# A change to a kernel

A Trainium2 kernel in raw Bass. Each change is traced through the code before it is run; then its result is given, and at the end why.

## The inputs

From the reference program:

~~~python
kernel_name = 'mk_conv_seq_d2_conv_nchw1024_r2_ce673d'
~~~

The reference program's inputs, by name, type and shape:

~~~text
x: float32 [32, 512, 14, 14]
L0_conv_w1: float32 [128, 512, 1, 1]
L0_conv_b1: float32 [128]
L0_conv_g1: float32 [128]
L0_conv_be1: float32 [128]
L0_conv_w2: float32 [128, 128, 3, 3]
L0_conv_b2: float32 [128]
L0_conv_g2: float32 [128]
L0_conv_be2: float32 [128]
L0_conv_w3: float32 [512, 128, 1, 1]
L0_conv_b3: float32 [512]
L0_conv_g3: float32 [512]
L0_conv_be3: float32 [512]
L0_conv_residual_scale: float32 [1]
L1_conv_w1: float32 [128, 512, 1, 1]
L1_conv_w2: float32 [128, 128, 3, 3]
L1_conv_w3: float32 [512, 128, 1, 1]
L1_conv_bias1b: float32 [1]
L1_conv_bias2a: float32 [1]
L1_conv_bias2b: float32 [1]
L1_conv_bias3a: float32 [1]
L1_conv_bias3b: float32 [1]
L1_conv_rscale: float32 [1]
L1_conv_rbias: float32 [1]
~~~

## The kernel

This version passes the check below. Parts that the changes do not touch are left out, as marked.

~~~python
from contextlib import ExitStack
import concourse.bass as bass
from concourse import mybir
F32 = mybir.dt.float32
F32R = mybir.dt.float32r
BF16 = mybir.dt.bfloat16
ALU = mybir.AluOpType
ACT = mybir.ActivationFunctionType
AXIS = mybir.AxisListType
P = 128
IMAGES, CHANNELS, H, W = 32, 512, 14, 14
CT = CHANNELS // P
QI = 4
Q = IMAGES // QI
U = 2 * Q
RW = QI * W
HALF = H // 2
N = HALF * RW
NQ = 2 * N
TAPS = 9
U3 = 12
WT = CT + TAPS + CT
BANK = 512
BANKS = 8
EPS = 1e-5
TINY = 1e-30
COUNT = float(IMAGES * H * W)
XQ = 4
XS = 4
CHUNKS = Q * NQ // P
BATCHES = -(-CHUNKS // 4)
B1, G1, BE1, B2, G2, BE2, B3, G3, BE3, NPAR = 0, 1, 2, 3, 4, 5, 6, 10, 14, 18
RES_SCALE, RSCALE, RBIAS, BIAS1B, BIAS2A, BIAS2B, BIAS3A, BIAS3B, NSC = 0, 1, 2, 3, 4, 5, 6, 7, 8
def build(nc, x_in, w0_in, w1_in, par_in, scal_in, out):
    with ExitStack() as ctx:
# ... lines 36 to 41 left out
        XB = 4 * CT * N
# ... lines 43 to 51 left out
        def place(name, shape, dtype, offset):
            return nc.alloc_sbuf_tensor_at(name, shape, dtype, offset=offset)
# ... lines 54 to 58 left out
        VB = 4 * 4 * N
        VK = ("vf", "vh")
        v0f, v0l, v0h = ([place(f"{n}0_{b}", [P, 4, N], d, work_at + (2 * b + k) * VB) for b in range(2)]
                         for n, d, k in (("vf", F32, 0), ("vl", F32R, 0), ("vh", F32R, 1)))
        PB = 4 * 2 * (HALF + 1) * RW
# ... lines 64 to 74 left out
        xh = place("xh", [P, CT, NQ], F32R, work_at)
        xl = place("xl", [P, CT, NQ], F32R, work_at + 2 * XB)
        t1p = a1p[0]
        v_at = work_at + 4 * XB + PB
        v_places = (v_at, y_at)
        vf, vl, vh = ([place(f"{n}1_{b}", [P, 4, N], d, v_places[b] + k * VB) for b in range(2)]
                      for n, d, k in (("vf", F32, 0), ("vl", F32R, 0), ("vh", F32R, 1)))
        t2_at = v_at + 2 * VB
        t2f = place("t2f", [P, NQ], F32, t2_at)
        t2h = place("t2h", [P, NQ], F32R, t2_at + 4 * NQ)
        t2l = place("t2l", [P, NQ], F32R, t2_at + 8 * NQ)
        a2h = place("a2h", [P, NQ], F32R, t2_at + 12 * NQ)
        a2l = place("a2l", [P, NQ], F32R, t2_at + 16 * NQ)
        assert t2_at + 20 * NQ <= work_at + 56896 and raw3_at + 4 * (CT + 3) * P <= t2_at + 12 * NQ
        def halves(name, n, offset):
            return (place(name + "h", [P, n, P], F32R, offset), place(name + "l", [P, n, P], F32R, offset + 4 * n * P))
        wa0, wa1 = halves("wa0", CT, wa_at), halves("wa1", CT, wa_at)
        wu0, wu1 = halves("wu0", U3, wu_at), halves("wu1", U3, wu_at)
        wc, wd = halves("wc", CT, wc_at), halves("wd", CT, wd_at)
# ... lines 94 to 102 left out
        par, scal = small("par", NPAR), small("scal", NSC)
# ... lines 104 to 114 left out
        bias_t1, bias_t2, bias_y = small("bias_t1", 1), small("bias_t2", 1), small("bias_y", 1)
# ... lines 116 to 118 left out
        ps = ctx.enter_context(nc.psum_tensor("ps", [P, BANKS, BANK], F32))
        def sem(name):
            return ctx.enter_context(nc.semaphore(name))
# ... lines 122 to 125 left out
        out_stored = sem("out_stored")
# ... lines 127 to 131 left out
        wch_ready, wcl_ready, wdh_ready, wah_ready, wb_ready = (
            sem(n) for n in ("wch_ready", "wcl_ready", "wdh_ready", "wah_ready", "wb_ready"))
# ... lines 134 to 136 left out
        var_ready, std_ready, bn_ready, mean_ready = (sem(n) for n in ("var_ready", "std_ready", "bn_ready", "mean_ready"))
        a1_ready, v0_ready, v0h_ready, v0l_ready, conv2_done = (
            sem(n) for n in ("a1_ready", "v0_ready", "v0h_ready", "v0l_ready", "conv2_done"))
# ... lines 140 to 143 left out
        hh_ready, smat_ready, t_done, z_ready, q_done, m3_done = (
            sem(n) for n in ("hh_ready", "smat_ready", "t_done", "z_ready", "q_done", "m3_done"))
        a2h_ready, a2l_ready, a_done, s_ready, x1_ready = (
            sem(n) for n in ("a2h_ready", "a2l_ready", "a_done", "s_ready", "x1_ready"))
        xh_ready, xl_ready, b_done, t1_ready, v_ready = (
            sem(n) for n in ("xh_ready", "xl_ready", "b_done", "t1_ready", "v_ready"))
        vh_ready, vl_ready, m_done, ta_ready, tb_ready = (
            sem(n) for n in ("vh_ready", "vl_ready", "m_done", "ta_ready", "tb_ready"))
        t2_ready, t2h_ready, t2l_ready, d_done, sum_ready, y_ready = (
            sem(n) for n in ("t2_ready", "t2h_ready", "t2l_ready", "d_done", "sum_ready", "y_ready"))
        block = ctx.enter_context(nc.Block())
        def y_unit(u):
            return y[:, u // 2, (u % 2) * N:(u % 2 + 1) * N]
        def x_quad(q, c):
            return x[:, 2 * q:2 * q + 2, c, :]
        def flat(ap):
            return ap.rearrange("p a b -> p (a b)")
        def pair(ap):
            return ap.rearrange("p (k n) -> p k n", k=2)
        def padded(buf):
            return buf[:, :, :]
        def even_odd(buf):
            return buf[:, 0, 0:N], buf[:, 1, RW:RW + N]
        def into_padded(buf):
            start = flat(buf[:, :, :])
            step = (HALF + 1) * RW + RW
            return bass.AP(tensor=start.tensor, offset=start.offset, ap=[list(start.ap[0]), [step, 2], [1, N]])
        POOL_RELU = (2, 4, 6)
        ACT_RELU = tuple(q for q in range(Q) if q not in POOL_RELU)
        def quads_of(batch):
            return min((4 * batch + 4) * P - 1, CHUNKS * P - 1) // NQ + 1
        def chunks(batch):
            return range(4 * batch, min(4 * batch + 4, CHUNKS))
        def slot_a(q, c):
            return 2 * (c % 2) if q < 3 else 0
        def slot_d(q, c):
            return 2 * (c % 2) if q >= Q - 3 else 2
        @block.sync
        def _(sync):
            def load_x(u):
                sync.dma_start(x[:, u, :, :], x_in[:, u, :, :]).then_inc(x_loaded[u % XQ], 16)
            sync.dma_start(raw[:, 0:CT], w0_in[:, 0:CT]).then_inc(w0_loaded, 16)
            for c in range(CT):
                sync.dma_start(x[:, 0, c, :], x_in[:, 0, c, :]).then_inc(x0_loaded[c], 16)
            for u in range(1, XQ):
                load_x(u)
            sync.dma_start(raw[:, CT:CT + TAPS], w0_in[:, CT:CT + TAPS]).then_inc(w0u_loaded, 16)
            for c in range(CT):
                sync.wait_ge(x0_loaded[c], 16)
            load_x(XQ)
            for u in range(XQ + 1, U):
                sync.wait_ge(x_loaded[u % XQ], 16 * ((u - 1) // XQ if u % XQ == 0 else u // XQ))
                load_x(u)
            sync.wait_ge(xl0_ready, U - 2)
            sync.wait_ge(conv1_done, U)
            sync.dma_start(raw3[:, :, :], w0_in[:, CT + TAPS:WT]).then_inc(w03_loaded, 16)
            sync.dma_start(raw1[:, :, :], w1_in).then_inc(w1_loaded, 16)
            for q in range(Q):
                if q < Q - 1:
                    sync.wait_ge(y_ready, 2 * q + 2)
                    sync.dma_start(out[:, 2 * q:2 * q + 2, :, :], x[:, 2 * q:2 * q + 2, :, :]).then_inc(out_stored, 16)
                else:
                    for c in range(CT):
                        sync.wait_ge(y_ready, 2 * q + c + 1)
                        sync.dma_start(out[:, 2 * q:2 * q + 2, c, :], x_quad(q, c)).then_inc(out_stored, 16)
            sync.wait_ge(out_stored, 16 * (Q - 1 + CT))
        @block.gpsimd
        def _(pool):
            steps = [0]
            def chain(instruction):
                steps[0] += 1
                instruction.then_inc(pool_done, 1)
                pool.wait_ge(pool_done, steps[0])
            def split_low(low, full, high):
                return nc.gpsimd.tensor_tensor(low, full, high.bitcast(F32), ALU.subtract)
            pool.wait_ge(conv1_done, U)
# ... lines 220 to 246 left out
        def _(act):
# ... lines 248 to 258 left out
            def evacuate1(u):
                act.wait_ge(conv1_done, u + 1)
                nc.scalar.activation(y_unit(u), ps[:, u % XS, 0:N], ACT.Copy).then_inc(y1_ready, 1)
# ... lines 262 to 279 left out
            def square_root(n, w=1):
                act.wait_ge(var_ready, n)
                nc.scalar.activation(std[:, 0:w], var_eps[:, 0:w], ACT.Sqrt).then_inc(std_ready, 1)
# ... lines 283 to 350 left out
            def high_a2(q):
                if q in POOL_RELU:
                    act.wait_ge(a2_pool, POOL_RELU.index(q) + 1)
                else:
                    act.wait_ge(a2_act, ACT_RELU.index(q) + 1)
                if q > 0:
                    act.wait_ge(a_done, CT * q)
                nc.scalar.activation(a2h[:, :], y[:, q, :], ACT.Copy).then_inc(a2h_ready, 1)
            act.wait_ge(moments_done, BATCHES)
            nc.scalar.activation(hh[:, :], ps[:, 4, 0:P], ACT.Copy).then_inc(hh_ready, 1)
            high_a2(0)
            square_root(3, CT)
            act.wait_ge(bn_ready, 3)
            def relu1(q, c):
                act.wait_ge(s_ready, CT * q + c + 1)
                nc.scalar.activation(x_quad(q, c), x_quad(q, c), ACT.Relu, bias=shift3[:, c:c + 1]).then_inc(x1_ready, 1)
            def high_x(q, k):
                act.wait_ge(x1_ready, CT * q + 2 * k + 2)
                if q > 0:
                    act.wait_ge(b_done, q)
                part = slice(2 * k, 2 * k + 2)
                nc.scalar.activation(xh[:, part, :].rearrange("p c (u n) -> p c u n", u=2),
                                     x[:, 2 * q:2 * q + 2, part, :].rearrange("p u c n -> p c u n"), ACT.Copy).then_inc(xh_ready, 1)
            def fill_t1(q):
                act.wait_ge(b_done, q + 1)
                if q > 0:
                    act.wait_ge(v_ready, 2 * q)
                nc.scalar.activation(into_padded(t1p), ps[:, 0:2, 0:N], ACT.Identity, bias=bias_t1[:, 0:1]).then_inc(t1_ready, 1)
            def high_v(q, k):
                act.wait_ge(v_ready, 2 * q + k + 1)
                part = slice(2 * k, 2 * k + 2)
                nc.scalar.activation(vh[q % 2][:, part, :], vf[q % 2][:, part, :], ACT.Copy).then_inc(vh_ready, 1)
            def evacuate_m(q):
                act.wait_ge(m_done, 4 * q + 2)
                if q > 0:
                    act.wait_ge(t2l_ready, q)
                nc.scalar.activation(t2f[:, N:NQ], ps[:, 4, 0:N], ACT.Copy, scale=-1.0)
                nc.scalar.activation(t2f[:, 0:N], ps[:, 5, 0:N], ACT.Copy).then_inc(ta_ready, 1)
            def high_t2(q):
                act.wait_ge(t2_ready, q + 1)
                if q > 0:
                    act.wait_ge(d_done, CT * q)
                nc.scalar.activation(t2h[:, :], t2f[:, :], ACT.Identity, bias=bias_t2[:, 0:1]).then_inc(t2h_ready, 1)
            def finish(q, k):
                act.wait_ge(sum_ready, CT * q + CT)
                unit = x[:, 2 * q + k, :, :]
                nc.scalar.activation(unit, unit, ACT.Relu, bias=bias_y[:, 0:1]).then_inc(y_ready, 1)
            def finish_last(c):
                act.wait_ge(sum_ready, CT * (Q - 1) + c + 1)
                nc.scalar.activation(x_quad(Q - 1, c), x_quad(Q - 1, c), ACT.Relu, bias=bias_y[:, 0:1]).then_inc(y_ready, 1)
            for t in range(-3, Q + 1):
                if 0 <= t + 1 < Q:
                    fill_t1(t + 1)
                    high_v(t + 1, 0)
                    high_v(t + 1, 1)
                if t + 3 < Q:
                    relu1(t + 3, 0)
                if 0 <= t + 2 < Q:
                    high_x(t + 2, 0)
                if 0 <= t < Q:
                    evacuate_m(t)
                if t + 3 < Q:
                    relu1(t + 3, 1)
                if 0 <= t + 2 < Q:
                    high_x(t + 2, 1)
                if 0 <= t - 2 < Q - 1:
                    finish(t - 2, 0)
                if t + 3 < Q:
                    relu1(t + 3, 2)
                if 0 <= t - 2 < Q - 1:
                    finish(t - 2, 1)
                if t + 3 < Q:
                    relu1(t + 3, 3)
                if t + 4 < Q:
                    high_a2(t + 4)
                if 0 <= t < Q:
                    high_t2(t)
            for c in range(CT):
                finish_last(c)
        @block.vector
        def _(dve):
            steps = [0]
# ... lines 433 to 438 left out
            dve.wait_ge(w1h_ready, 1)
            nc.vector.tensor_tensor(wa0[1][:, :, :], raw[:, 0:CT], wa0[0][:, :, :].bitcast(F32), ALU.subtract).then_inc(w1l_ready, 1)
            def split_low(u):
                dve.wait_ge(xh0_ready, u)
# ... lines 443 to 489 left out
            def col(c, w=1):
                return par[:, c:c + w]
# ... lines 492 to 515 left out
            def twice(ap):
                return ap.unsqueeze(1).broadcast_to([P, 2, N])
# ... lines 518 to 540 left out
            def sc(c):
                return scal[:, c:c + 1]
# ... lines 543 to 589 left out
            chain(nc.vector.reduce_sum(amean[:, :], asum[:, :], AXIS.X))
            nc.vector.tensor_scalar(amean[:, :], amean[:, :], 1.0 / COUNT, None, ALU.mult).then_inc(asum_ready, 1)
            dve.wait_ge(hh_ready, 1)
            nc.vector.scalar_tensor_tensor(smat[:, :], ps[:, 4, P:2 * P], 2.0, hh[:, :], ALU.mult, ALU.add).then_inc(smat_ready, 1)
            def low_a2(q):
                dve.wait_ge(a2h_ready, q + 1)
                if q > 0:
                    dve.wait_ge(a_done, CT * q)
                nc.vector.tensor_tensor(a2l[:, :], y[:, q, :], a2h[:, :].bitcast(F32), ALU.subtract).then_inc(a2l_ready, 1)
            low_a2(0)
            dve.wait_ge(t_done, 1)
            nc.vector.tensor_tensor(z[:, :], ps[:, 5, :], flat(raw3[:, :, :]), ALU.mult).then_inc(z_ready, 1)
            dve.wait_ge(m3_done, 1)
            chain(nc.vector.tensor_copy(mean3[:, :], ps[:, 6, 0:CT]))
            nc.vector.tensor_tensor(square3[:, :], mean3[:, :], mean3[:, :], ALU.mult)
            chain(nc.vector.tensor_tensor(mean3[:, :], mean3[:, :], col(B3, CT), ALU.add))
            nc.vector.tensor_tensor(mean_off[:, :], mean3[:, :], col(B3, CT), ALU.subtract).then_inc(mean_ready, 1)
            dve.wait_ge(mean_ready, 3)
            dve.wait_ge(q_done, 1)
# ... lines 609 to 611 left out
            def sum1(q, c):
                dve.wait_ge(a_done, CT * q + c + 1)
                bank = slot_a(q, c)
                nc.vector.scalar_tensor_tensor(x_quad(q, c), ps[:, bank:bank + 2, 0:N], scale3[:, c:c + 1], x_quad(q, c),
                                               ALU.mult, ALU.add).then_inc(s_ready, 1)
            def low_x(q, c):
                dve.wait_ge(xh_ready, 2 * q + c // 2 + 1)
                nc.vector.tensor_tensor(pair(xl[:, c, :]), x_quad(q, c), pair(xh[:, c, :]).bitcast(F32), ALU.subtract).then_inc(xl_ready, 1)
            def v_sums(q, k):
                if k == 0:
                    dve.wait_ge(t1_ready, q + 1)
                    if q >= 2:
                        dve.wait_ge(m_done, 4 * (q - 1))
                    if q == 0:
                        dve.wait_ge(wb_ready, 3)
                transform(vf[q % 2], t1p, k, v_ready)
            def v_low(q, k):
                dve.wait_ge(vh_ready, 2 * q + k + 1)
                part = slice(2 * k, 2 * k + 2)
                nc.vector.tensor_tensor(vl[q % 2][:, part, :], vf[q % 2][:, part, :], vh[q % 2][:, part, :].bitcast(F32),
                                        ALU.subtract).then_inc(vl_ready, 1)
            def t2_sum(q):
                dve.wait_ge(m_done, 4 * q + 3)
                dve.wait_ge(ta_ready, q + 1)
                nc.vector.scalar_tensor_tensor(pair(t2f[:, :]), twice(ps[:, 6, 0:N]), 0.5, pair(t2f[:, :]), ALU.mult, ALU.add).then_inc(tb_ready, 1)
            def t2_last(q):
                dve.wait_ge(m_done, 4 * q + 4)
                dve.wait_ge(tb_ready, q + 1)
                nc.vector.scalar_tensor_tensor(t2f[:, 0:N], ps[:, 7, 0:N], 0.5, t2f[:, 0:N], ALU.mult, ALU.add)
                nc.vector.scalar_tensor_tensor(t2f[:, N:NQ], ps[:, 7, 0:N], -0.5, t2f[:, N:NQ], ALU.mult, ALU.add).then_inc(t2_ready, 1)
            def low_t2(q):
                dve.wait_ge(t2h_ready, q + 1)
                nc.vector.scalar_tensor_tensor(t2l[:, :], t2f[:, :], bias_t2[:, 0:1], t2h[:, :].bitcast(F32), ALU.add, ALU.subtract).then_inc(t2l_ready, 1)
            def sum2(q, c):
                dve.wait_ge(d_done, CT * q + c + 1)
                bank = slot_d(q, c)
                nc.vector.scalar_tensor_tensor(x_quad(q, c), ps[:, bank:bank + 2, 0:N], scal[:, RSCALE:RSCALE + 1], x_quad(q, c),
                                               ALU.mult, ALU.add).then_inc(sum_ready, 1)
            for t in range(-3, Q + 1):
                a, b, v, m, d = t + 3 < Q, 0 <= t + 2 < Q, 0 <= t + 1 < Q, 0 <= t < Q, 0 <= t - 1 < Q
                if d:
                    low_t2(t - 1)
                if v:
                    v_sums(t + 1, 0)
                    v_sums(t + 1, 1)
                if a:
                    sum1(t + 3, 0)
                if d:
                    sum2(t - 1, 0)
                if v:
                    v_low(t + 1, 0)
                    v_low(t + 1, 1)
                if a:
                    sum1(t + 3, 1)
                if d:
                    sum2(t - 1, 1)
                if b:
                    low_x(t + 2, 0)
                if m:
                    t2_sum(t)
                if a:
                    sum1(t + 3, 2)
                if d:
                    sum2(t - 1, 2)
                if b:
                    low_x(t + 2, 1)
                if m:
                    t2_last(t)
                if a:
                    sum1(t + 3, 3)
                if b:
                    low_x(t + 2, 2)
                if d:
                    sum2(t - 1, 3)
                if b:
                    low_x(t + 2, 3)
                if t + 4 < Q:
                    low_a2(t + 4)
        @block.tensor
        def _(pe):
            def keep_warm(count, bank):
                for _ in range(count):
                    nc.tensor.matmul(ps[:, bank, 0:N], warm[:, 0:P], warm[:, :], start=True, stop=True)
            def three(bank, w, t, h, l, start, stop):
                for i, (a, v) in enumerate(((w[0], h), (w[0], l), (w[1], h))):
                    last = nc.tensor.matmul(ps[:, bank, 0:N], a[:, t, :], v, start=start and i == 0, stop=stop and i == 2)
                return last
            def by_tile(bank, split, ready):
                for c in range(CT):
                    pe.wait_ge(ready, c + 1)
# ... lines 702 to 719 left out
            WINDOW = (1, 0, 2)
            def by_row(ap):
                return ap.rearrange("p (j w) -> p j w", w=RW)
            def window(bank, wu, k, dw, part, v, start, stop):
                a, b = max(1 - dw, 0) * QI, max(dw - 1, 0) * QI
                return nc.tensor.matmul(by_row(ps[:, bank, 0:N])[:, :, a:RW - b], wu[part][:, TILE[k] + dw, :], by_row(v[:, k, :])[:, :, b:RW - a],
                                        start=start, stop=stop)
            TILE = (3, 0, 6, 9)
            def product(bank, wu, k, h, l):
                for i, dw in enumerate(WINDOW):
                    for j, (part, v) in enumerate(((0, h), (0, l), (1, h))):
                        last = window(bank + k, wu, k, dw, part, v, i + j == 0, i + j == 4)
                return last
            pe.wait_ge(u0l_ready, 1)
            pe.wait_ge(v0h_ready, 1)
# ... lines 735 to 739 left out
            for k in range(2):
                for dw in WINDOW:
                    last = window(k, wu0, k, dw, 0, v0l[0], False, dw == WINDOW[-1])
                last.then_inc(conv2_done, 1)
            pe.wait_ge(u0l_ready, 2)
            for q in range(Q):
                for k in range(0 if q > 0 else 2, 4):
                    pe.wait_ge(v0l_ready, 2 * q + k // 2 + 1)
                    if k == 0 and q > 1:
                        pe.wait_ge(y2_ready, q - 1)
                    product(4 * (q % 2), wu0, k, v0h[q % 2], v0l[q % 2]).then_inc(conv2_done, 1)
            pe.wait_ge(y2_ready, Q - 1)
            keep_warm(22, 0)
            def turn(i):
                last_quad = quads_of(i)
                pe.wait_ge(a2_act, sum(q < last_quad for q in ACT_RELU))
                if last_quad > POOL_RELU[0]:
                    pe.wait_ge(a2_pool, sum(q < last_quad for q in POOL_RELU))
                if i >= 4:
                    pe.wait_ge(tl_ready, i - 3)
                for k, j in enumerate(chunks(i)):
                    last = nc.tensor.transpose(ps[:, i % 4, k * P:(k + 1) * P], y[:, :, :].rearrange("p q n -> p (q n)")[:, j * P:(j + 1) * P], ident[:, :])
                last.then_inc(turned, 1)
            def moments(i):
                pe.wait_ge(tl_ready, i + 1)
                for k, j in enumerate(chunks(i)):
                    last = nc.tensor.matmul(ps[:, 4, 0:2 * P], at3[i % 3][:, k, 0:P], at3[i % 3][:, k, :], start=j == 0, stop=j == CHUNKS - 1)
                last.then_inc(moments_done, 1)
            pe.wait_ge(y2_ready, Q)
            pe.wait_ge(ident_ready, 1)
# ... lines 770 to 773 left out
            moments(BATCHES - 2)
            moments(BATCHES - 1)
            def conv_a(q, c):
                bank = slot_a(q, c)
                for k in range(2):
                    part = slice(k * N, k * N + N)
                    last = three(bank + k, wc, c, a2h[:, part], a2l[:, part], True, True)
                last.then_inc(a_done, 1)
            def wait_a(q, c):
                if c == 0:
                    pe.wait_ge(a2l_ready, q + 1)
                if q < 3:
                    if CT * q + c - 1 > 0:
                        pe.wait_ge(s_ready, CT * q + c - 1)
                    if q == 2 and c == 0:
                        pe.wait_ge(t1_ready, 1)
                else:
                    pe.wait_ge(s_ready, CT * q + c)
                    if c == 0:
                        pe.wait_ge(t1_ready, q - 1)
            pe.wait_ge(asum_ready, len(POOL_RELU) + 1)
            for c in range(CT):
                last = nc.tensor.matmul(ps[:, 6, c:c + 1], raw3[:, c, :], amean[:, :], start=True, stop=True)
            last.then_inc(m3_done, 1)
            pe.wait_ge(smat_ready, 1)
            nc.tensor.matmul(ps[:, 5, :], smat[:, :], flat(raw3[:, :, :]), start=True, stop=True).then_inc(t_done, 1)
            pe.wait_ge(wcl_ready, 1)
            wait_a(0, 0)
            conv_a(0, 0)
            pe.wait_ge(z_ready, 1)
            for c in range(CT):
                last = nc.tensor.matmul(ps[:, 7, c:c + 1], z[:, c * P:(c + 1) * P], one[:, :], start=True, stop=True)
            last.then_inc(q_done, 1)
            conv_a(0, 1)
            keep_warm(6, 5)
            def conv_b(q):
                pe.wait_ge(wb_ready, 1)
                pe.wait_ge(s_ready, min(CT * (q + 2), CT * Q) if q > 0 else 2 * CT)
                for c in range(CT):
                    pe.wait_ge(xl_ready, CT * q + c + 1)
                    for k in range(2):
                        part = slice(k * N, k * N + N)
                        last = three(k, wa1, c, xh[:, c, part], xl[:, c, part], c == 0, c == CT - 1)
                last.then_inc(b_done, 1)
            def conv_m(q, k):
                if q == 0 and k == 0:
                    pe.wait_ge(wb_ready, 2)
                pe.wait_ge(vl_ready, 2 * q + k // 2 + 1)
                if q > 0:
                    if k < 2:
                        pe.wait_ge(ta_ready, q)
                    elif k == 2:
                        pe.wait_ge(tb_ready, q)
                    else:
                        pe.wait_ge(t2_ready, q)
                product(4, wu1, k, vh[q % 2], vl[q % 2]).then_inc(m_done, 1)
            def conv_d(q, c):
                if q == 0 and c == 0:
                    pe.wait_ge(wb_ready, 3)
                if c == 0:
                    pe.wait_ge(t2l_ready, q + 1)
                if q < Q - 3:
                    if q == 0 and c == 0:
                        pe.wait_ge(s_ready, CT * 3)
                    else:
                        pe.wait_ge(sum_ready, CT * q + c)
                elif q == Q - 3:
                    pe.wait_ge(sum_ready, CT * q + max(c - 1, 0))
                    if c == 0:
                        pe.wait_ge(t1_ready, Q)
                else:
                    pe.wait_ge(sum_ready, CT * q + c - 1)
                bank = slot_d(q, c)
                for k in range(2):
                    part = slice(k * N, k * N + N)
                    last = three(bank + k, wd, c, t2h[:, part], t2l[:, part], True, True)
                last.then_inc(d_done, 1)
            for t in range(-3, Q + 1):
                for c in range(CT):
                    if 0 <= t < Q:
                        conv_m(t, c)
                    if t + 3 < Q and not (t == -3 and c < 2):
                        wait_a(t + 3, c)
                        conv_a(t + 3, c)
                    if 0 <= t - 1 < Q:
                        conv_d(t - 1, c)
                if 0 <= t + 2 < Q:
                    conv_b(t + 2)
def kernel(x, L0_conv_w1, L0_conv_b1, L0_conv_g1, L0_conv_be1, L0_conv_w2, L0_conv_b2, L0_conv_g2, L0_conv_be2,
           L0_conv_w3, L0_conv_b3, L0_conv_g3, L0_conv_be3, L0_conv_residual_scale, L1_conv_w1, L1_conv_w2,
           L1_conv_w3, L1_conv_bias1b, L1_conv_bias2a, L1_conv_bias2b, L1_conv_bias3a, L1_conv_bias3b,
# ... lines 865 to 873 left out
    def columns(*vectors):
        return np.ascontiguousarray(np.concatenate([np.asarray(v).reshape(-1, P).T for v in vectors], axis=1))
# ... lines 876 to 886 left out
    args = [nc.dram_tensor(n, a.shape, mybir.dt.from_np(a.dtype), kind="ExternalInput").ap() for n, a in arrays.items()]
    out = nc.dram_tensor("out_dram", (P, U, CT, N), F32, kind="ExternalOutput").ap()
# ... lines 889 to 893 left out
~~~

## The check

Each version is built for the chip and then run in the instruction-level simulator with its race detector on. The run must end, and the outputs must be finite and agree with the reference within bounds. A version can fail by a data race, a semaphore race, a deadlock, NaN or inf, wrong values, a read of memory that it has not written, or a refusal by the build. The simulator fills memory that was never written with NaN and refuses most reads of bytes that still belong to an earlier tile.

## Change 1, to the kernel above

~~~diff
--- before.py
+++ after.py
@@ -174,10 +174,23 @@
             return min((4 * batch + 4) * P - 1, CHUNKS * P - 1) // NQ + 1
         def chunks(batch):
             return range(4 * batch, min(4 * batch + 4, CHUNKS))
+        SY, SZ, SX, SW = 0, 2, 4, 6
+        def slot_m(q, k):
+            return (SY if q % 2 else SX) + k if k < 2 else SW + k - 2
         def slot_a(q, c):
-            return 2 * (c % 2) if q < 3 else 0
+            if q < 2:
+                return (SY, SZ, SX, SW)[c]
+            if q == 2:
+                return (SZ, SW)[c % 2]
+            return SY if q % 2 else SX
+        def slot_b(q):
+            return SY if q % 2 or q == 0 else SX
         def slot_d(q, c):
-            return 2 * (c % 2) if q >= Q - 3 else 2
+            return {Q - 4: (SZ, SX, SZ, SX), Q - 3: (SZ, SY, SZ, SX), Q - 2: (SZ, SX, SY, SW), Q - 1: (SZ, SX, SY, SW)}.get(q, (SZ,) * CT)[c]
+        def halves_a(q):
+            return (t2h, t2l) if q in (1, 3) else (a2h, a2l)
+        def halves_t2(q):
+            return (a2h, a2l) if q in (Q - 3, Q - 1) else (t2h, t2l)
         @block.sync
         def _(sync):
             def load_x(u):
@@ -198,15 +211,17 @@
             sync.wait_ge(conv1_done, U)
             sync.dma_start(raw3[:, :, :], w0_in[:, CT + TAPS:WT]).then_inc(w03_loaded, 16)
             sync.dma_start(raw1[:, :, :], w1_in).then_inc(w1_loaded, 16)
-            for q in range(Q):
-                if q < Q - 1:
-                    sync.wait_ge(y_ready, 2 * q + 2)
-                    sync.dma_start(out[:, 2 * q:2 * q + 2, :, :], x[:, 2 * q:2 * q + 2, :, :]).then_inc(out_stored, 16)
-                else:
-                    for c in range(CT):
-                        sync.wait_ge(y_ready, 2 * q + c + 1)
-                        sync.dma_start(out[:, 2 * q:2 * q + 2, c, :], x_quad(q, c)).then_inc(out_stored, 16)
-            sync.wait_ge(out_stored, 16 * (Q - 1 + CT))
+            for q in range(Q - 2):
+                sync.wait_ge(y_ready, 2 * q + 2)
+                sync.dma_start(out[:, 2 * q:2 * q + 2, :, :], x[:, 2 * q:2 * q + 2, :, :]).then_inc(out_stored, 16)
+            for c in range(2 * CT - 1):
+                q = Q - 2 + c // CT
+                sync.wait_ge(y_ready, 2 * (Q - 2) + c + 1)
+                sync.dma_start(out[:, 2 * q:2 * q + 2, c % CT, :], x_quad(q, c % CT)).then_inc(out_stored, 16)
+            for k in range(2):
+                sync.wait_ge(y_ready, 2 * (Q - 2) + 2 * CT + k)
+                sync.dma_start(out[:, U - 2 + k, CT - 1, :], x[:, U - 2 + k, CT - 1, :]).then_inc(out_stored, 16)
+            sync.wait_ge(out_stored, 16 * (Q - 2 + 2 * CT + 1))
         @block.gpsimd
         def _(pool):
             steps = [0]
@@ -353,13 +368,18 @@
                     act.wait_ge(a2_pool, POOL_RELU.index(q) + 1)
                 else:
                     act.wait_ge(a2_act, ACT_RELU.index(q) + 1)
-                if q > 0:
-                    act.wait_ge(a_done, CT * q)
-                nc.scalar.activation(a2h[:, :], y[:, q, :], ACT.Copy).then_inc(a2h_ready, 1)
+                if q == 1:
+                    act.wait_ge(z_ready, 1)
+                    act.wait_ge(m3_done, 1)
+                    act.wait_ge(wcl_ready, 1)
+                if q >= 2:
+                    act.wait_ge(a_done, CT * (q - 1) if q < 5 else CT * q)
+                nc.scalar.activation(halves_a(q)[0][:, :], y[:, q, :], ACT.Copy).then_inc(a2h_ready, 1)
             act.wait_ge(moments_done, BATCHES)
             nc.scalar.activation(hh[:, :], ps[:, 4, 0:P], ACT.Copy).then_inc(hh_ready, 1)
             high_a2(0)
             square_root(3, CT)
+            high_a2(1)
             act.wait_ge(bn_ready, 3)
             def relu1(q, c):
                 act.wait_ge(s_ready, CT * q + c + 1)
@@ -367,15 +387,15 @@
             def high_x(q, k):
                 act.wait_ge(x1_ready, CT * q + 2 * k + 2)
                 if q > 0:
-                    act.wait_ge(b_done, q)
+                    act.wait_ge(b_done, CT * (q - 1) + 2 * k + 2)
                 part = slice(2 * k, 2 * k + 2)
                 nc.scalar.activation(xh[:, part, :].rearrange("p c (u n) -> p c u n", u=2),
                                      x[:, 2 * q:2 * q + 2, part, :].rearrange("p u c n -> p c u n"), ACT.Copy).then_inc(xh_ready, 1)
             def fill_t1(q):
-                act.wait_ge(b_done, q + 1)
+                act.wait_ge(b_done, CT * q + CT)
                 if q > 0:
                     act.wait_ge(v_ready, 2 * q)
-                nc.scalar.activation(into_padded(t1p), ps[:, 0:2, 0:N], ACT.Identity, bias=bias_t1[:, 0:1]).then_inc(t1_ready, 1)
+                nc.scalar.activation(into_padded(t1p), ps[:, slot_b(q):slot_b(q) + 2, 0:N], ACT.Identity, bias=bias_t1[:, 0:1]).then_inc(t1_ready, 1)
             def high_v(q, k):
                 act.wait_ge(v_ready, 2 * q + k + 1)
                 part = slice(2 * k, 2 * k + 2)
@@ -384,49 +404,96 @@
                 act.wait_ge(m_done, 4 * q + 2)
                 if q > 0:
                     act.wait_ge(t2l_ready, q)
-                nc.scalar.activation(t2f[:, N:NQ], ps[:, 4, 0:N], ACT.Copy, scale=-1.0)
-                nc.scalar.activation(t2f[:, 0:N], ps[:, 5, 0:N], ACT.Copy).then_inc(ta_ready, 1)
+                nc.scalar.activation(t2f[:, N:NQ], ps[:, slot_m(q, 0), 0:N], ACT.Copy, scale=-1.0)
+                nc.scalar.activation(t2f[:, 0:N], ps[:, slot_m(q, 1), 0:N], ACT.Copy).then_inc(ta_ready, 1)
             def high_t2(q):
                 act.wait_ge(t2_ready, q + 1)
-                if q > 0:
-                    act.wait_ge(d_done, CT * q)
-                nc.scalar.activation(t2h[:, :], t2f[:, :], ACT.Identity, bias=bias_t2[:, 0:1]).then_inc(t2h_ready, 1)
+                if q == 0:
+                    act.wait_ge(a_done, CT * 4)
+                elif q == Q - 3:
+                    act.wait_ge(a_done, CT * Q)
+                else:
+                    act.wait_ge(d_done, CT * (q - 1) if q > Q - 3 else CT * q)
+                nc.scalar.activation(halves_t2(q)[0][:, :], t2f[:, :], ACT.Identity, bias=bias_t2[:, 0:1]).then_inc(t2h_ready, 1)
             def finish(q, k):
                 act.wait_ge(sum_ready, CT * q + CT)
                 unit = x[:, 2 * q + k, :, :]
                 nc.scalar.activation(unit, unit, ACT.Relu, bias=bias_y[:, 0:1]).then_inc(y_ready, 1)
-            def finish_last(c):
-                act.wait_ge(sum_ready, CT * (Q - 1) + c + 1)
-                nc.scalar.activation(x_quad(Q - 1, c), x_quad(Q - 1, c), ACT.Relu, bias=bias_y[:, 0:1]).then_inc(y_ready, 1)
-            for t in range(-3, Q + 1):
-                if 0 <= t + 1 < Q:
-                    fill_t1(t + 1)
-                    high_v(t + 1, 0)
-                    high_v(t + 1, 1)
-                if t + 3 < Q:
-                    relu1(t + 3, 0)
-                if 0 <= t + 2 < Q:
-                    high_x(t + 2, 0)
-                if 0 <= t < Q:
-                    evacuate_m(t)
-                if t + 3 < Q:
-                    relu1(t + 3, 1)
-                if 0 <= t + 2 < Q:
-                    high_x(t + 2, 1)
-                if 0 <= t - 2 < Q - 1:
+            def finish_tile(q, c):
+                act.wait_ge(sum_ready, CT * q + c + 1)
+                nc.scalar.activation(x_quad(q, c), x_quad(q, c), ACT.Relu, bias=bias_y[:, 0:1]).then_inc(y_ready, 1)
+            def finish_half(k):
+                act.wait_ge(sum_ready, CT * Q + k)
+                half = x[:, U - 2 + k, CT - 1, :]
+                nc.scalar.activation(half, half, ACT.Relu, bias=bias_y[:, 0:1]).then_inc(y_ready, 1)
+            high_a2(2)
+            relu1(0, 0)
+            relu1(0, 1)
+            high_x(0, 0)
+            relu1(0, 2)
+            relu1(0, 3)
+            high_x(0, 1)
+            relu1(1, 0)
+            relu1(1, 1)
+            relu1(1, 2)
+            high_x(1, 0)
+            high_a2(3)
+            relu1(1, 3)
+            fill_t1(0)
+            high_x(1, 1)
+            relu1(2, 0)
+            high_v(0, 0)
+            relu1(2, 1)
+            high_v(0, 1)
+            for t in range(Q - 3):
+                high_x(t + 2, 0)
+                if t > 0:
+                    high_t2(t - 1)
+                fill_t1(t + 1)
+                if t == 0:
+                    relu1(2, 2)
+                    relu1(2, 3)
+                high_x(t + 2, 1)
+                if t >= 2:
                     finish(t - 2, 0)
-                if t + 3 < Q:
-                    relu1(t + 3, 2)
-                if 0 <= t - 2 < Q - 1:
+                high_v(t + 1, 0)
+                relu1(t + 3, 0)
+                evacuate_m(t)
+                if t >= 2:
                     finish(t - 2, 1)
-                if t + 3 < Q:
-                    relu1(t + 3, 3)
+                relu1(t + 3, 1)
+                high_v(t + 1, 1)
+                relu1(t + 3, 2)
                 if t + 4 < Q:
                     high_a2(t + 4)
-                if 0 <= t < Q:
-                    high_t2(t)
-            for c in range(CT):
-                finish_last(c)
+                relu1(t + 3, 3)
+            high_t2(Q - 4)
+            finish(Q - 5, 0)
+            high_x(Q - 1, 0)
+            fill_t1(Q - 2)
+            high_x(Q - 1, 1)
+            finish(Q - 5, 1)
+            evacuate_m(Q - 3)
+            high_v(Q - 2, 0)
+            high_t2(Q - 3)
+            finish(Q - 4, 0)
+            high_v(Q - 2, 1)
+            finish(Q - 4, 1)
+            fill_t1(Q - 1)
+            high_v(Q - 1, 0)
+            evacuate_m(Q - 2)
+            high_v(Q - 1, 1)
+            high_t2(Q - 2)
+            finish(Q - 3, 0)
+            evacuate_m(Q - 1)
+            finish(Q - 3, 1)
+            high_t2(Q - 1)
+            for c in range(CT):
+                finish_tile(Q - 2, c)
+            for c in range(CT - 1):
+                finish_tile(Q - 1, c)
+            for k in range(2):
+                finish_half(k)
         @block.vector
         def _(dve):
             steps = [0]
@@ -593,9 +660,8 @@
             nc.vector.scalar_tensor_tensor(smat[:, :], ps[:, 4, P:2 * P], 2.0, hh[:, :], ALU.mult, ALU.add).then_inc(smat_ready, 1)
             def low_a2(q):
                 dve.wait_ge(a2h_ready, q + 1)
-                if q > 0:
-                    dve.wait_ge(a_done, CT * q)
-                nc.vector.tensor_tensor(a2l[:, :], y[:, q, :], a2h[:, :].bitcast(F32), ALU.subtract).then_inc(a2l_ready, 1)
+                high, low = halves_a(q)
+                nc.vector.tensor_tensor(low[:, :], y[:, q, :], high[:, :].bitcast(F32), ALU.subtract).then_inc(a2l_ready, 1)
             low_a2(0)
             dve.wait_ge(t_done, 1)
             nc.vector.tensor_tensor(z[:, :], ps[:, 5, :], flat(raw3[:, :, :]), ALU.mult).then_inc(z_ready, 1)
@@ -633,60 +699,115 @@
             def t2_sum(q):
                 dve.wait_ge(m_done, 4 * q + 3)
                 dve.wait_ge(ta_ready, q + 1)
-                nc.vector.scalar_tensor_tensor(pair(t2f[:, :]), twice(ps[:, 6, 0:N]), 0.5, pair(t2f[:, :]), ALU.mult, ALU.add).then_inc(tb_ready, 1)
+                nc.vector.scalar_tensor_tensor(pair(t2f[:, :]), twice(ps[:, SW, 0:N]), 0.5, pair(t2f[:, :]), ALU.mult, ALU.add).then_inc(tb_ready, 1)
             def t2_last(q):
                 dve.wait_ge(m_done, 4 * q + 4)
                 dve.wait_ge(tb_ready, q + 1)
-                nc.vector.scalar_tensor_tensor(t2f[:, 0:N], ps[:, 7, 0:N], 0.5, t2f[:, 0:N], ALU.mult, ALU.add)
-                nc.vector.scalar_tensor_tensor(t2f[:, N:NQ], ps[:, 7, 0:N], -0.5, t2f[:, N:NQ], ALU.mult, ALU.add).then_inc(t2_ready, 1)
+                nc.vector.scalar_tensor_tensor(t2f[:, 0:N], ps[:, SW + 1, 0:N], 0.5, t2f[:, 0:N], ALU.mult, ALU.add)
+                nc.vector.scalar_tensor_tensor(t2f[:, N:NQ], ps[:, SW + 1, 0:N], -0.5, t2f[:, N:NQ], ALU.mult, ALU.add).then_inc(t2_ready, 1)
             def low_t2(q):
                 dve.wait_ge(t2h_ready, q + 1)
-                nc.vector.scalar_tensor_tensor(t2l[:, :], t2f[:, :], bias_t2[:, 0:1], t2h[:, :].bitcast(F32), ALU.add, ALU.subtract).then_inc(t2l_ready, 1)
+                high, low = halves_t2(q)
+                nc.vector.scalar_tensor_tensor(low[:, :], t2f[:, :], bias_t2[:, 0:1], high[:, :].bitcast(F32), ALU.add, ALU.subtract).then_inc(t2l_ready, 1)
             def sum2(q, c):
                 dve.wait_ge(d_done, CT * q + c + 1)
                 bank = slot_d(q, c)
                 nc.vector.scalar_tensor_tensor(x_quad(q, c), ps[:, bank:bank + 2, 0:N], scal[:, RSCALE:RSCALE + 1], x_quad(q, c),
                                                ALU.mult, ALU.add).then_inc(sum_ready, 1)
-            for t in range(-3, Q + 1):
-                a, b, v, m, d = t + 3 < Q, 0 <= t + 2 < Q, 0 <= t + 1 < Q, 0 <= t < Q, 0 <= t - 1 < Q
-                if d:
+            def sum2_half(k):
+                dve.wait_ge(d_done, CT * Q + k)
+                half = x[:, U - 2 + k, CT - 1, :]
+                nc.vector.scalar_tensor_tensor(half, ps[:, slot_d(Q - 1, CT - 1) + k, 0:N], scal[:, RSCALE:RSCALE + 1], half,
+                                               ALU.mult, ALU.add).then_inc(sum_ready, 1)
+            low_a2(1)
+            for c in range(CT):
+                sum1(0, c)
+            sum1(1, 0)
+            sum1(1, 1)
+            low_x(0, 0)
+            low_x(0, 1)
+            low_a2(2)
+            sum1(1, 2)
+            low_x(0, 2)
+            low_x(0, 3)
+            sum1(1, 3)
+            low_x(1, 0)
+            low_x(1, 1)
+            sum1(2, 0)
+            sum1(2, 1)
+            v_sums(0, 0)
+            low_x(1, 2)
+            low_x(1, 3)
+            v_sums(0, 1)
+            v_low(0, 0)
+            low_a2(3)
+            v_low(0, 1)
+            sum1(2, 2)
+            sum1(2, 3)
+            for t in range(Q - 3):
+                low_x(t + 2, 0)
+                low_x(t + 2, 1)
+                if t > 0:
                     low_t2(t - 1)
-                if v:
-                    v_sums(t + 1, 0)
-                    v_sums(t + 1, 1)
-                if a:
-                    sum1(t + 3, 0)
-                if d:
+                v_sums(t + 1, 0)
+                sum1(t + 3, 0)
+                if t > 0:
                     sum2(t - 1, 0)
-                if v:
-                    v_low(t + 1, 0)
-                    v_low(t + 1, 1)
-                if a:
-                    sum1(t + 3, 1)
-                if d:
+                low_x(t + 2, 2)
+                low_x(t + 2, 3)
+                sum1(t + 3, 1)
+                if t > 0:
                     sum2(t - 1, 1)
-                if b:
-                    low_x(t + 2, 0)
-                if m:
-                    t2_sum(t)
-                if a:
-                    sum1(t + 3, 2)
-                if d:
+                v_sums(t + 1, 1)
+                v_low(t + 1, 0)
+                sum1(t + 3, 2)
+                if t > 0:
                     sum2(t - 1, 2)
-                if b:
-                    low_x(t + 2, 1)
-                if m:
-                    t2_last(t)
-                if a:
-                    sum1(t + 3, 3)
-                if b:
-                    low_x(t + 2, 2)
-                if d:
-                    sum2(t - 1, 3)
-                if b:
-                    low_x(t + 2, 3)
+                t2_sum(t)
+                v_low(t + 1, 1)
+                sum1(t + 3, 3)
                 if t + 4 < Q:
                     low_a2(t + 4)
+                t2_last(t)
+                if t > 0:
+                    sum2(t - 1, 3)
+            low_t2(Q - 4)
+            low_x(Q - 1, 0)
+            low_x(Q - 1, 1)
+            v_sums(Q - 2, 0)
+            sum2(Q - 4, 0)
+            low_x(Q - 1, 2)
+            sum2(Q - 4, 1)
+            low_x(Q - 1, 3)
+            v_low(Q - 2, 0)
+            t2_sum(Q - 3)
+            sum2(Q - 4, 2)
+            t2_last(Q - 3)
+            sum2(Q - 4, 3)
+            v_sums(Q - 2, 1)
+            low_t2(Q - 3)
+            v_low(Q - 2, 1)
+            v_sums(Q - 1, 0)
+            sum2(Q - 3, 0)
+            v_sums(Q - 1, 1)
+            v_low(Q - 1, 0)
+            sum2(Q - 3, 1)
+            t2_sum(Q - 2)
+            v_low(Q - 1, 1)
+            sum2(Q - 3, 2)
+            t2_last(Q - 2)
+            sum2(Q - 3, 3)
+            low_t2(Q - 2)
+            t2_sum(Q - 1)
+            t2_last(Q - 1)
+            sum2(Q - 2, 0)
+            low_t2(Q - 1)
+            for c in range(1, CT):
+                sum2(Q - 2, c)
+            for c in range(CT - 1):
+                sum2(Q - 1, c)
+            for k in range(2):
+                sum2_half(k)
         @block.tensor
         def _(pe):
             def keep_warm(count, bank):
@@ -728,7 +849,7 @@
             def product(bank, wu, k, h, l):
                 for i, dw in enumerate(WINDOW):
                     for j, (part, v) in enumerate(((0, h), (0, l), (1, h))):
-                        last = window(bank + k, wu, k, dw, part, v, i + j == 0, i + j == 4)
+                        last = window(bank, wu, k, dw, part, v, i + j == 0, i + j == 4)
                 return last
             pe.wait_ge(u0l_ready, 1)
             pe.wait_ge(v0h_ready, 1)
@@ -747,7 +868,7 @@
                     pe.wait_ge(v0l_ready, 2 * q + k // 2 + 1)
                     if k == 0 and q > 1:
                         pe.wait_ge(y2_ready, q - 1)
-                    product(4 * (q % 2), wu0, k, v0h[q % 2], v0l[q % 2]).then_inc(conv2_done, 1)
+                    product(4 * (q % 2) + k, wu0, k, v0h[q % 2], v0l[q % 2]).then_inc(conv2_done, 1)
             pe.wait_ge(y2_ready, Q - 1)
             keep_warm(22, 0)
             def turn(i):
@@ -774,23 +895,22 @@
             moments(BATCHES - 2)
             moments(BATCHES - 1)
             def conv_a(q, c):
-                bank = slot_a(q, c)
+                if c == 0:
+                    pe.wait_ge(a2l_ready, q + 1)
+                if q == 1:
+                    pe.wait_ge(s_ready, c + 1)
+                elif q == 2:
+                    pe.wait_ge(s_ready, (6, 8, 9, 10)[c])
+                elif q > 2:
+                    if c == 0:
+                        pe.wait_ge(t1_ready, q - 1)
+                    else:
+                        pe.wait_ge(s_ready, CT * q + c)
+                high, low = halves_a(q)
                 for k in range(2):
                     part = slice(k * N, k * N + N)
-                    last = three(bank + k, wc, c, a2h[:, part], a2l[:, part], True, True)
+                    last = three(slot_a(q, c) + k, wc, c, high[:, part], low[:, part], True, True)
                 last.then_inc(a_done, 1)
-            def wait_a(q, c):
-                if c == 0:
-                    pe.wait_ge(a2l_ready, q + 1)
-                if q < 3:
-                    if CT * q + c - 1 > 0:
-                        pe.wait_ge(s_ready, CT * q + c - 1)
-                    if q == 2 and c == 0:
-                        pe.wait_ge(t1_ready, 1)
-                else:
-                    pe.wait_ge(s_ready, CT * q + c)
-                    if c == 0:
-                        pe.wait_ge(t1_ready, q - 1)
             pe.wait_ge(asum_ready, len(POOL_RELU) + 1)
             for c in range(CT):
                 last = nc.tensor.matmul(ps[:, 6, c:c + 1], raw3[:, c, :], amean[:, :], start=True, stop=True)
@@ -798,67 +918,106 @@
             pe.wait_ge(smat_ready, 1)
             nc.tensor.matmul(ps[:, 5, :], smat[:, :], flat(raw3[:, :, :]), start=True, stop=True).then_inc(t_done, 1)
             pe.wait_ge(wcl_ready, 1)
-            wait_a(0, 0)
             conv_a(0, 0)
             pe.wait_ge(z_ready, 1)
             for c in range(CT):
                 last = nc.tensor.matmul(ps[:, 7, c:c + 1], z[:, c * P:(c + 1) * P], one[:, :], start=True, stop=True)
             last.then_inc(q_done, 1)
             conv_a(0, 1)
-            keep_warm(6, 5)
-            def conv_b(q):
-                pe.wait_ge(wb_ready, 1)
-                pe.wait_ge(s_ready, min(CT * (q + 2), CT * Q) if q > 0 else 2 * CT)
-                for c in range(CT):
-                    pe.wait_ge(xl_ready, CT * q + c + 1)
-                    for k in range(2):
-                        part = slice(k * N, k * N + N)
-                        last = three(k, wa1, c, xh[:, c, part], xl[:, c, part], c == 0, c == CT - 1)
+            conv_a(0, 2)
+            pe.wait_ge(var_ready, 3)
+            conv_a(0, 3)
+            keep_warm(4, SZ + 1)
+            def conv_b(q, c):
+                if q == 0 and c == 0:
+                    pe.wait_ge(wb_ready, 1)
+                    pe.wait_ge(s_ready, CT + 1)
+                if q == 1 and c == 0:
+                    pe.wait_ge(t1_ready, 1)
+                if q > 1 and c == 0:
+                    pe.wait_ge(ta_ready, q - 1)
+                pe.wait_ge(xl_ready, CT * q + c + 1)
+                for k in range(2):
+                    part = slice(k * N, k * N + N)
+                    last = three(slot_b(q) + k, wa1, c, xh[:, c, part], xl[:, c, part], c == 0, c == CT - 1)
                 last.then_inc(b_done, 1)
             def conv_m(q, k):
                 if q == 0 and k == 0:
                     pe.wait_ge(wb_ready, 2)
                 pe.wait_ge(vl_ready, 2 * q + k // 2 + 1)
-                if q > 0:
-                    if k < 2:
-                        pe.wait_ge(ta_ready, q)
-                    elif k == 2:
-                        pe.wait_ge(tb_ready, q)
-                    else:
-                        pe.wait_ge(t2_ready, q)
-                product(4, wu1, k, vh[q % 2], vl[q % 2]).then_inc(m_done, 1)
+                if k < 2:
+                    if 0 < q < Q - 2:
+                        pe.wait_ge(s_ready, CT * (q + 3))
+                    elif q > 0:
+                        pe.wait_ge(sum_ready, CT * (Q - 3) if q == Q - 2 else CT * (Q - 3) + 2)
+                elif q == 0:
+                    pe.wait_ge(s_ready, CT * 3)
+                elif k == 2:
+                    pe.wait_ge(tb_ready, q)
+                else:
+                    pe.wait_ge(t2_ready, q)
+                product(slot_m(q, k), wu1, k, vh[q % 2], vl[q % 2]).then_inc(m_done, 1)
             def conv_d(q, c):
                 if q == 0 and c == 0:
                     pe.wait_ge(wb_ready, 3)
                 if c == 0:
                     pe.wait_ge(t2l_ready, q + 1)
-                if q < Q - 3:
-                    if q == 0 and c == 0:
+                if q < Q - 4:
+                    if q + c > 0:
+                        pe.wait_ge(sum_ready, CT * q + c)
+                    else:
                         pe.wait_ge(s_ready, CT * 3)
+                elif q == Q - 4:
+                    if c == 1:
+                        pe.wait_ge(t1_ready, Q - 1)
                     else:
-                        pe.wait_ge(sum_ready, CT * q + c)
+                        pe.wait_ge(sum_ready, CT * q + max(c - 1, 0))
                 elif q == Q - 3:
-                    pe.wait_ge(sum_ready, CT * q + max(c - 1, 0))
-                    if c == 0:
+                    if c == 1:
                         pe.wait_ge(t1_ready, Q)
+                    elif c == 3:
+                        pe.wait_ge(ta_ready, Q - 1)
+                    else:
+                        pe.wait_ge(sum_ready, CT * q - 1 if c == 0 else CT * q + 1)
+                elif q == Q - 2:
+                    if c < 2:
+                        pe.wait_ge(sum_ready, CT * q - 1 + c)
+                    elif c == 2:
+                        pe.wait_ge(ta_ready, Q)
+                    else:
+                        pe.wait_ge(t2_ready, Q)
                 else:
-                    pe.wait_ge(sum_ready, CT * q + c - 1)
-                bank = slot_d(q, c)
+                    pe.wait_ge(sum_ready, CT * (q - 1) + c + 1)
+                high, low = halves_t2(q)
                 for k in range(2):
                     part = slice(k * N, k * N + N)
-                    last = three(bank + k, wd, c, t2h[:, part], t2l[:, part], True, True)
+                    last = three(slot_d(q, c) + k, wd, c, high[:, part], low[:, part], True, True)
+                    if q == Q - 1 and c == CT - 1 and k == 0:
+                        last.then_inc(d_done, 1)
                 last.then_inc(d_done, 1)
-            for t in range(-3, Q + 1):
+            for q in range(3):
                 for c in range(CT):
-                    if 0 <= t < Q:
-                        conv_m(t, c)
-                    if t + 3 < Q and not (t == -3 and c < 2):
-                        wait_a(t + 3, c)
+                    if q > 0:
+                        conv_a(q, c)
+                if q > 0:
+                    for c in range(CT):
+                        conv_b(q - 1, c)
+            for t in range(Q - 1):
+                for c in range(CT):
+                    conv_m(t, c)
+                    if t + 3 < Q:
                         conv_a(t + 3, c)
-                    if 0 <= t - 1 < Q:
+                    if t > 0:
                         conv_d(t - 1, c)
-                if 0 <= t + 2 < Q:
-                    conv_b(t + 2)
+                if t + 2 < Q:
+                    for c in range(CT):
+                        conv_b(t + 2, c)
+            for k in range(4):
+                conv_m(Q - 1, k)
+            for c in range(CT):
+                conv_d(Q - 2, c)
+            for c in range(CT):
+                conv_d(Q - 1, c)
 def kernel(x, L0_conv_w1, L0_conv_b1, L0_conv_g1, L0_conv_be1, L0_conv_w2, L0_conv_b2, L0_conv_g2, L0_conv_be2,
            L0_conv_w3, L0_conv_b3, L0_conv_g3, L0_conv_be3, L0_conv_residual_scale, L1_conv_w1, L1_conv_w2,
            L1_conv_w3, L1_conv_bias1b, L1_conv_bias2a, L1_conv_bias2b, L1_conv_bias3a, L1_conv_bias3b,
~~~

### Trace

1. Inventory, in the diff's order.
- New names SY=0, SZ=2, SX=4, SW=6, and new `slot_m`, `slot_a`, `slot_b`, `slot_d`. Each base means a bank pair, so all eight banks are named.
- `halves_a` and `halves_t2` pick between a2h/a2l and t2h/t2l.
- sync: the output stores are re-split, with quads Q-2 and Q-1 by tile and the last tile in halves. The `out_stored` total changes.
- ACT: `high_a2` gets new waits, `high_a2(1)` is moved early, `high_x` and `fill_t1` count b_done per tile, `evacuate_m` reads `slot_m`, and `high_t2` gets new waits. `finish_tile` and `finish_half` are added and the schedule is unrolled.
- DVE: `low_a2` loses its a_done wait, `low_t2` goes through `halves_t2`, and `sum2_half` and a new order are added.
- PE: `product` takes a bank directly, and `conv_a`, `conv_b`, `conv_m`, `conv_d` get new banks and waits. The prologue now runs four conv_a tiles of quad 0, `wait_ge(var_ready, 3)` and `keep_warm(4, SZ + 1)`. The main loop is rearranged.

2. Constants: Q=8, CT=4, U=16, N=392, NQ=784. A half needs 392 fp32 in a 512-fp32 bank, so each tile occupies exactly two banks, `slot + k`.

3. Stores. There are Q-2=6 whole quads, 2*CT-1=7 tiles and 2 halves, or 15 DMAs. The final wait is 16*(6+8+1)=240=16*15. The y_ready steps are 12 from quads 0 to 5, then `12+c+1` for c=0..6, giving 13..19, then `12+8+k`=20 and 21. ACT gives 12 from `finish` on quads 0..5, 4 from quad 6, 3 from quad 7 and 2 halves, or 21. The counts close.

4. `product(bank, ...)` no longer adds k. The conv2 call passes `4 * (q % 2) + k`, which restores the old bank. `conv_m` passes `slot_m(q, k)`: for k=0,1 it is 4,5 (q even) or 0,1 (q odd), and for k=2,3 it is 6,7. `t2_sum` reads SW and `t2_last` reads SW+1, which match.

5. `high_a2(1)` writes t2h, and the assert lets raw3 and its neighbours reach below t2_at+12*NQ. Could it overwrite raw3 while that is still read? The waits are z_ready 1, m3_done 1 and wcl_ready 1. z reads raw3 on DVE after t_done, the m3 matmuls read raw3 on PE, and the conversion into wc lies behind wcl_ready, whose code is left out. The printed readers are covered by `act.wait_ge(z_ready, 1)` and `act.wait_ge(m3_done, 1)`.

6. Prologue banks, tile by tile.
- conv_a(0,0) writes banks 0,1.
- conv_a(0,1) writes `SZ + k`, banks 2,3, and raises a_done to 2.
- conv_a(0,2) writes banks 4,5. Bank 4 held the moments, read by hh on ACT and smat on DVE; PE waited smat_ready 1, and smat followed hh_ready. Bank 5 held t, and PE waited z_ready 1 before this point. Closed.
- conv_a(0,3) writes banks 6,7. Bank 6 is read by the chained copy to mean3, and bank 7 by lines left out just before the third variance. `pe.wait_ge(var_ready, 3)` stands in front. As far as the printed order shows, that releases both.

7. After conv_a(0,3) all eight banks hold results of quad 0. Next comes `keep_warm(4, SZ + 1)`. Which bank is that, and who still needs it? It issues `nc.tensor.matmul(ps[:, 3, 0:N], warm[:, 0:P], warm[:, :], start=True, stop=True)` four times. Bank 3 columns 0:392 are the second half of conv_a(0,1). The reader is `sum1(0, 1)`, which takes `ps[:, 2:4, 0:N]` after `dve.wait_ge(a_done, 2)`.

8. Does any wait put sum1(0,1) before keep_warm? PE's last waits are z_ready 1 and var_ready 3, and both come before any sum1. The first s_ready wait on PE is in conv_a(1,0), `pe.wait_ge(s_ready, c + 1)`, after keep_warm. Nothing orders the read first.

9. Does any wait put keep_warm before the read? keep_warm increments nothing. DVE waits a_done 1 and then 2, both raised before keep_warm is issued. PE queue order covers only PE instructions. So a PE write and a DVE read of bank 3, over all quadrants, are unordered both ways. The Trainium skill's page on PSUM calls simultaneous TensorE and VectorE use of one bank and quadrant a collision with a hardware error. If the warm matmuls finish first, the read finds warm*warm in place of conv_a(0,1), since `start=True` overwrites. In the old code `keep_warm(6, 5)` used bank 5, while quad 0's tiles lay in banks 0 to 3 and bank 5's t had already been read (z_ready). The new order gives no such free bank.

10. Could the DVE read be certain to come early by timing? sum1(0,0) follows the scale computation, which needs std_ready after var_ready 3, while PE needs only six more conv_a matmuls and the keep_warm ones after the same var_ready. Timing, if anything, favours overwriting first. Either way there is no ordering edge.

11. Remaining bank handovers. conv_a(1,c) waits s_ready c+1, freeing the same slot of quad 0. conv_b(0) on SY waits s_ready 5, which is sum1(1,0). conv_a(2,c) waits 6, 8, 9, 10, which match tiles (1,1), (1,3), (2,0), (2,1) in SZ, SW, SZ, SW. conv_b(1) on SY waits t1_ready 1. conv_m(0,0) on SX needs s_ready 7, and 8 was already met. These close.

12. Middle trip t=2: conv_m(2,0) on SX waits s_ready 20, past sum1(4,3), the last user of SX as conv_a(4). conv_a(5,0) on SY waits t1_ready 4, freeing conv_b(3). conv_b(4) on SX waits ta_ready 3, freeing conv_m(2,0..1). Closed.

13. Half-buffer reuse. high_a2(2) writes a2h after a_done 4, high_a2(3) writes t2h after a_done 8, and high_t2(0) writes t2h after a_done 16. The low halves follow through a2h_ready or t2h_ready, which carries the same release to DVE. For q=5, high_t2 writes a2h after a_done 32. Closed.

14. End: conv_d(7,3) increments d_done after k=0 and again after k=1, reaching 32 and 33. `sum2_half(k)` waits 32+k, and sum_ready runs to 33, as `finish_half` expects at 32+k. Closed.

15. Weighing: the bookkeeping of slots and counts holds at the places followed, but the warm-up matmuls target a live bank with no edge to its reader on any schedule. The race detector should report the PE write against the DVE read of bank 3. Wrong values would be the secondary effect. The forecast is a data race.

Verdict before the run: it fails with a data race (chance of passing: 4 in 100).

### Result

The version failed with a data race.

~~~text
PsumBankConflict: PSUM bank conflict (core 0): DVE READ(ps) and the earlier PE WRITE(ps) both use PSUM bank 3, partitions 0-31, and nothing orders them: the earlier instruction is PE instruction #675 and engine DVE is only synchronized with PE instructions through #659.
Prior Instruction I-2299 :  PE Matmult out=[dt.float32@ps_set+1536:[[4096, 128], [1, 392]]] in=[dt.bfloat16@warm_132_set:[[392, 128], [1, 392]], dt.bfloat16@warm_132_set:[[392, 128], [1, 128]]] start_tensor_calc=True stop_tensor_calc=True tile_size=(128, 128) tile_position=(0, 0) 
Current Instruction I-1147 : DVE TensorScalarPtr wait:S[a_done]>=2 out=[dt.float32@x_49_set+392:[[25088, 128], [1568, 2], [1, 392]]] in=[dt.float32@ps_set+1024:[[4096, 128], [512, 2], [1, 392]], dt.float32@scale3_112_set+1:[[4, 128], [1, 1]], dt.float32@x_49_set+392:[[25088, 128], [1568, 2], [1, 392]]] op0=AluOpType.mult reverse0=False op1=AluOpType.add reverse1=False apply_transpose=False is_tensor_scalar_addr=False is_scalar_tensor_tensor=True is_tensor_tensor_scan=False negate_second_output=False  update:S[s_ready]++1
~~~

## Trying a fix

Steps 7 to 9 found this fault. The earlier PE write, #675, is the fourth matmul of `keep_warm(4, SZ + 1)` in bank 3; I-1147 is `sum1(0, 1)`, released by `a_done` 2. Subtracting sixteen matmuls gives #659, `conv_a(0, 1)`'s last. The warm-up needs a dead bank.

~~~diff
--- before.py
+++ after.py
@@ -927,6 +927,6 @@
             conv_a(0, 2)
             pe.wait_ge(var_ready, 3)
+            keep_warm(4, SW + 1)
             conv_a(0, 3)
-            keep_warm(4, SZ + 1)
             def conv_b(q, c):
                 if q == 0 and c == 0:
~~~

The four matmuls now write bank 7 after `var_ready` 3, and `conv_a(0, 3)` overwrites them with `start=True` in PE order before `a_done` 4 releases the reader. No count changes. That `var_ready` 3 frees bank 7 rests on left-out lines, but `conv_a(0, 3)` already relied on it and no earlier message arose. Later bank handovers and tail counts close on recounting; a fault hidden in left-out lines is the remaining risk. Chance of passing: 88 in 100.

The patched version passed the check.

The run confirms that no bank conflict remains and that outputs agree in the simulator; the patched version was not run on a chip. The patch cures the fault: bank 7 is overwritten by `conv_a(0, 3)` in PE order before its reader is released. All four warm-up matmuls stay, but they now precede that tile instead of following it. That `var_ready` 3 frees bank 7 fits the pass, but the lines that read the bank before it are left out.

## Why change 1 failed

The deciding rule, that two engines using one PSUM bank and quadrant need an order between them, comes from the check and from the Trainium skill's PSUM page. Before the change, bank 5 was safe for warming: quad 0's tiles used banks 0 to 3, and `z_ready` stood behind the DVE read of t.

A chip could be harmed: for accesses that overlap in time that page gives `PSUM_COLLISION` with wrong reads, and a late read would take the warm product (not run).

The trace in hindsight. The forecast of a data race was right, and steps 7 to 9 decided it. Step 6's release of banks 6 and 7 before `var_ready` 3, step 5's raw3 reader behind `wcl_ready`, and step 10's timing of the scale computation rest on left-out lines; the finding does not need them. The pass of the patched version, as far as the simulator goes, supports the handovers closed in steps 11 to 14.

To carry over. When a change moves result tiles or warm-up matmuls to other PSUM banks, check each warm-up or dummy matmul's bank and quadrants for an access by another engine that nothing orders with it, and order the two: for example, the matmul comes after a wait for that access, or the access comes after a wait for an increment raised by that matmul or by a later one in PE order, directly or through another engine's wait.
